# A change to a kernel

A Trainium2 kernel in raw Bass. Each change is traced through the code before it is run; then its result is given, and at the end why.

## The inputs

From the reference program:

~~~python
kernel_name = 'mk_decoder_postln_d1_seqx_r2_21c912'
~~~

The reference program's inputs, by name, type and shape:

~~~text
x: float32 [4, 2048, 512]
ctx_1024: float32 [4, 154, 512]
mask_Bx1x1xS2_ik0: int32 [4, 1, 1, 154]
L0_attn_W_qk: float32 [512, 512]
L0_attn_W_v: float32 [512, 512]
L0_attn_alibi_slope: float32 [1]
L0_xattn_Wv: float32 [512, 512]
L0_xattn_Wk: float32 [512, 512]
L0_xattn_Wq: float32 [512, 512]
L0_xattn_Wo: float32 [512, 512]
L0_ffn_Wv: float32 [512, 512]
L0_ffn_bv: float32 [512]
L0_ffn_Wg: float32 [8, 512]
L0_ffn_bg: float32 [8]
L0_ffn_Wp: float32 [8, 8, 512]
L0_ffn_alpha: float32 []
L0_ffn_g_r: float32 [8]
L0_ffn_b_r: float32 [8]
L0_ffn_g_c: float32 [8]
L0_ffn_b_c: float32 [8]
L0_ffn_W1: float32 [8, 32, 512]
L0_ffn_b1: float32 [8, 32]
L0_ffn_W2: float32 [8, 512, 32]
L0_ffn_b2: float32 [8, 512]
~~~

## The kernel

This version passes the check below. Parts that the changes do not touch are left out, as marked.

~~~python
from contextlib import ExitStack
import concourse.bass as bass
from concourse import mybir
P = 128
B, S, D = 4, 2048, 512
C = D // P
NT = S // P
CTX = 154
CREM = CTX - P
HEADS, DH = 16, 32
E, INNER, PV = 8, 32, 8
EPS = 1e-5
GW = E + E * PV + E * INNER
HP = 3 * P
VB = DH + 1
HALF = 8
NEG = -1.0e20
FROM_ONE = 1
# ... lines 19 to 25 left out
X = mybir.AxisListType.X
def product(pe, out, left, right, start, stop, skip=False):
    (lh, ll), (rh, rl) = left, right
    pe.matmul(out, ll, rh, start=start, stop=False, skip_group_check=skip)
    pe.matmul(out, lh, rl, start=False, stop=False, skip_group_check=skip)
    return pe.matmul(out, lh, rh, start=False, stop=stop, skip_group_check=skip)
class Chain:
    def __init__(self, engine, sem, per_pass, before=0):
        self.engine, self.sem, self.per_pass, self.n, self.before = engine, sem, per_pass, 0, before
    def link(self, ins, passes=0):
        self.n += 1
        ins.then_inc(self.sem, 1)
        self.engine.wait_ge(self.sem, passes * self.per_pass + self.before + self.n)
def context_part(nc, ctxT, wkT, wvT, mask, kT_d, vm_d, vr_d, mask_d):
    NB = B * CTX
    with ExitStack() as scope:
        def sb(name, shape, dt=F32):
            return scope.enter_context(nc.sbuf_tensor("ctx_" + name, shape, dt))
        def sem(name):
            return scope.enter_context(nc.semaphore(name))
        ctx_sb = sb("ctx_sb", [P, C, NB])
        wk = sb("wk", [P, C, D])
        wv = sb("wv", [P, C, D])
# ... lines 49 to 53 left out
        bank = [scope.enter_context(nc.psum_tensor(f"c_bank{i}", [P, 512], F32)) for i in range(8)]
# ... lines 55 to 57 left out
        v_full = sem("c_v_full")
# ... lines 59 to 65 left out
        def _(sp):
            sp.dma_start(ctx_sb[:], ctxT.rearrange("(c p) n -> p c n", p=P)).then_inc(loaded, 16)
            sp.dma_start(wk[:], wkT.rearrange("(c p) n -> p c n", p=P)).then_inc(loaded, 16)
            sp.dma_start(wv[:], wvT.rearrange("(c p) n -> p c n", p=P)).then_inc(loaded, 16)
# ... lines 70 to 75 left out
            sp.wait_ge(v_kept, B)
# ... lines 77 to 88 left out
        def _(pe):
            pe.wait_ge(loaded, 48)
            for c in range(C):
                for pair in range(2):
                    for e in range(C):
                        mm = pe.matmul(bank[2 * c + pair][:, 0:2 * CTX], wk[:, e, c * P:(c + 1) * P],
                                       ctx_sb[:, e, pair * 2 * CTX:(pair + 1) * 2 * CTX],
                                       start=(e == 0), stop=(e == C - 1))
                    mm.then_inc(k_full, 1)
            for b in range(B):
                for part, at, n in ((0, b * CTX, P), (1, b * CTX + P, CREM)):
                    pe.wait_ge(k_kept, b + 4 * part + 1)
                    for e in range(C):
                        mm = pe.matmul(bank[b + 4 * part][0:n, :], ctx_sb[:, e, at:at + n], wv[:, e, :],
                                       start=(e == 0), stop=(e == C - 1))
                mm.then_inc(v_full, 1)
        @block.scalar
        def _(act):
            for c in range(C):
                for pair in range(2):
                    act.wait_ge(k_full, 2 * c + pair + 1)
                    act.activation(kT[:, 2 * pair:2 * pair + 2, c, :],
                                   bank[2 * c + pair][:, 0:2 * CTX].rearrange("p (b n) -> p b n", b=2),
                                   ACT.Copy).then_inc(k_kept, 1)
        @block.vector
        def _(dve):
            dve.wait_ge(mask_loaded, 16)
            for copy in range(2):
                dve.tensor_scalar(mask_row[:, :, copy, :], mask_in[:], 0, NEG, ALU.is_equal, ALU.mult) \
                   .then_inc(mask_made, 1)
            dve.wait_ge(preset, 6)
            for b in range(B):
                dve.wait_ge(v_full, b + 1)
                for half in range(2):
                    dve.tensor_copy(
                        vm[:, b, half * HALF * VB:(half + 1) * HALF * VB].rearrange(
                            "p (r c v) -> p r c v", r=4, c=2)[:, :, :, 0:DH],
                        bank[b][:, half * 256:(half + 1) * 256].rearrange("p (c r d) -> p r c d", c=2, r=4))
                for j in range(4):
                    h0 = 4 * (j % 2) + j // 2
                    src = bank[4 + b][0:CREM, :].rearrange("p (a x) -> p a x", a=2)
                    for q in range(2):
                        last = dve.tensor_copy(
                            vr[32 * j:32 * j + CREM, b, :, j * VB:j * VB + DH].rearrange(
                                "p (a q) d -> p a q d", q=2)[:, :, q, :],
                            src[:, :, (h0 + 2 * q) * DH:(h0 + 2 * q + 1) * DH])
                last.then_inc(v_kept, 1)
def attention_part(nc, x_rows, xT_tiles, wqk_d, wvT_d, slope_d, x1_d):
# ... lines 137 to 162 stand in the diff
        def sem(name):
            return scope.enter_context(nc.semaphore(name))
        def split(name, shape):
            return sb(name + "_hi", shape, F32R), sb(name + "_lo", shape, F32R)
        xT = split("xT", [P, C, S])
        v = split("v", [P, NT, D])
        wqk = split("wqk", [P, C, D])
        wv = split("wv", [P, C, D])
        bias = sb("alibi", [P, S])
        probs = [sb(f"probs{i}", [P, S]) for i in range(2)]
        pT = [split(f"pT{i}", [P, 512]) for i in range(2)]
        qT = split("qT", [P, C, P])
        q_row = sb("q_row", [P, D])
        x_in = [sb(f"x_in{i}", [P, D]) for i in range(2)]
        res = [sb(f"res{i}", [P, D]) for i in range(2)]
        ident = sb("ident", [P, P])
        slope = sb("slope", [P, 1])
        chunk_max = sb("chunk_max", [P, 4])
        neg_max = sb("neg_max", [P, 2])
        row_sum = sb("row_sum", [P, 2])
        inv_sum = sb("inv_sum", [P, 1])
        stats = sb("stats", [P, 6])
        moments = sb("moments", [P, 2])
        spread = sb("spread", [P, 1])
        rstd = sb("rstd", [P, 1])
# ... lines 188 to 190 left out
        scores = [scope.enter_context(nc.psum_tensor(f"scores{i}", [P, 512], F32)) for i in range(4)]
        trp = [scope.enter_context(nc.psum_tensor(f"a_trp{i}", [P, 512], F32)) for i in range(2)]
        mmp = [scope.enter_context(nc.psum_tensor(f"a_mmp{i}", [P, 512], F32)) for i in range(2)]
        weight_in = sem("a_weight_in")
        weight_hi = sem("a_weight_hi")
        weight_lo = sem("a_weight_lo")
        slope_in = sem("a_slope_in")
        constants = sem("a_constants")
        x_in_full = [sem(f"a_x_in_full{i}") for i in range(2)]
        xT_hi = sem("a_xT_hi")
        xT_lo = sem("a_xT_lo")
        res_full = [sem(f"a_res_full{i}") for i in range(2)]
        stored = [sem(f"a_stored{i}") for i in range(2)]
        tr_full = sem("a_tr_full")
        tr_hi = sem("a_tr_hi")
        tr_free = [sem(f"a_tr_free{i}") for i in range(2)]
        v_full = sem("a_v_full")
        q_full = sem("a_q_full")
        v_hi = sem("a_v_hi")
        mm_free = [sem(f"a_mm_free{i}") for i in range(2)]
        s_full = sem("a_s_full")
        s_free = sem("a_s_free")
        max_ready = sem("a_max_ready")
        exp_done = sem("a_exp_done")
        pv_done = sem("a_pv_done")
        moments_ready = sem("a_moments_ready")
        spread_ready = sem("a_spread_ready")
        rstd_ready = sem("a_rstd_ready")
        x1_ready = sem("a_x1_ready")
# ... lines 220 to 229 stand in the diff
            sp.dma_start(stage[0], wqk_d.rearrange("(c p) n -> p c n", p=P)).then_inc(weight_in, 16)
            sp.wait_ge(weight_in, 16)
            sp.dma_start(stage[1], wvT_d.rearrange("(c p) n -> p c n", p=P)).then_inc(weight_in, 16)
            sp.dma_start(slope[:], slope_d.broadcast_to([P, 1])).then_inc(slope_in, 16)
            with sp.Fori(0, B) as b:
                for j in range(NT):
                    sp.wait_ge(xT_lo, b * NT + (FROM_ONE + max(j - 1, 0)))
                    sp.dma_start(x_in[j % 2][:], xT_tiles[bass.ds(b * NT + j, 1)].rearrange("a p n -> p (a n)")) \
                      .then_inc(x_in_full[j % 2], 16)
        @block.gpsimd
        def _(pool):
            pool.memset(ident[:], 0.0).then_inc(constants, 1)
            pool.wait_ge(constants, 1)
            pool.affine_select(out=ident[:], in_=ident[:], compare_op=ALU.not_equal, fill=1.0, base=0,
                               pattern=[[-1, P]], channel_multiplier=1).then_inc(constants, 1)
            pool.iota(bias[:], pattern=[[1, S]], base=-(S - P), channel_multiplier=-1,
                      allow_small_or_imprecise_dtypes=True).then_inc(constants, 1)
            pool.wait_ge(slope_in, 16)
            pool.wait_ge(constants, 3)
            pool.tensor_scalar(bias[:], bias[:], slope[:, 0:1], None, ALU.mult).then_inc(constants, 1)
            pool.wait_ge(constants, 4)
            pool.affine_select(out=bias[:], in_=bias[:], compare_op=ALU.is_ge, fill=CUT, base=S - P,
                               pattern=[[-1, S]], channel_multiplier=1).then_inc(constants, 1)
            pool.memset(minus_half[:], -0.5).then_inc(constants, 1)
            pool.memset(eps[:], EPS).then_inc(constants, 1)
            pool.wait_ge(constants, 7)
            for k, free in enumerate(stored):
                pool.dma_start(unused[:, k:k + 1], slope_d.broadcast_to([P, 1])).then_inc(free, 16)
            with pool.Fori(0, B) as b:
                for i in range(NT + 1):
                    if i < NT:
                        pool.wait_ge(stored[i % 2], 16 * (b * (NT // 2) + i // 2) + 16)
                        pool.sem_inc(passed, 1)
                        pool.dma_start(res[i % 2][:], x_rows[bass.ds(b * NT + i, 1)].rearrange("a p n -> p (a n)")) \
                            .then_inc(res_full[i % 2], 16)
                    if i > 0:
                        pool.wait_ge(moments_ready, b * NT + i)
                        pool.tensor_tensor(spread[:], moments[:, 1:2], eps[:], ALU.add).then_inc(spread_ready, 1)
                        pool.wait_ge(spread_ready, b * NT + i)
                        pool.tensor_tensor(rstd[:], spread[:], minus_half[:], ALU.pow).then_inc(rstd_ready, 1)
                        pool.wait_ge(x1_ready, b * NT + i)
                        pool.sem_inc(passed, 1)
                        pool.dma_start(x1_d[bass.ds(b * NT + i - 1, 1)].rearrange("a p n -> p (a n)"),
                                       res[(i - 1) % 2][:]).then_inc(stored[(i - 1) % 2], 16)
            for k in range(2):
# ... lines 275 to 308 stand in the diff
                        for c in range(C):
# ... lines 310 to 406 stand in the diff
                dve.wait_ge(weight_hi, w + 1)
                dve.tensor_tensor(pair[1][:], stage[w], pair[0][:].bitcast(F32), ALU.subtract).then_inc(weight_lo, 1)
            dve.wait_ge(weight_lo, 2)
# ... lines 410 to 432 stand in the diff
                        dve.sem_inc(passed, 1)
# ... lines 434 to 483 stand in the diff
    G = B * NT // T
    NH = 2 * T
    KINDS = {"Q": 1, "QA": 1, "QAM": 1, "QAMF": G - 3, "AMF": 1, "MF": 1, "F": 1}
    SCHEDULE = """
        scores.0 xq.2 x2T.0 exps.0 xq.3 ranks v.0 gate_exp x2T.1
        scores.1 pT.0.0 pT.0.1 v.1  pT.0.2 exps.1 vT.0 pv.0 weigh
        scores.2 pT.1.0 pT.1.1 gate.0 pT.1.2 exps.2 vT.1 pv.1 hT.0
        scores.3 pT.2.0 pT.2.1 w2.0 pT.2.2 oT.0 skip.0 exps.3 gate.1 hT.1 y.0 x2T.2 pv.2 wo.0
        scores.4 pT.3.0 pT.3.1 w2.1 pT.3.2 hT.2 skip.1 exps.4 x2.0 v.2 y.1 x2T.3 pv.3 vT.2
        scores.5 pT.4.0 pT.4.1 w2.2 pT.4.2 oT.1 skip.2 exps.5 gate.2 hT.3 y.2 pv.4 wo.1
        scores.6 pT.5.0 pT.5.1 v.3  pT.5.2 x1T.0 exps.6 x2.1 pv.5 x1T.1 vT.3
        scores.7 pT.6.0 pT.6.1 w2.3 pT.6.2 oT.2 skip.3 exps.7 x1T.2 y.3 pv.6 wo.2
        pT.7.0 pT.7.1 gate.3 pT.7.2 x1T.3 tanh x2.2 pv.7
        xq.0 oT.3 xq.1 moments wo.3 x2.3
    """
    STAGE = {step: stage for stage, steps in {
        "Q": "x1T xq.0 xq.1",
        "A": "xq.2 xq.3 scores exps pT pv oT wo x2",
        "M": "x2T v skip vT gate tanh moments",
        "F": "ranks gate_exp weigh hT w2 y"}.items() for step in steps.split()}
    def plan(kind):
        steps = [step for step in SCHEDULE.split()
                 if STAGE[step if step.startswith("xq") else step.split(".")[0]] in kind]
        return [(name, *map(int, at)) for name, *at in (step.split(".") for step in steps)]
    TRANSPOSES = ("x1T", "pT", "oT", "x2T", "vT", "hT")
    SPLIT = ("x1T", "oT", "x2T", "vT", "hT")
    PRODUCTS = ("xq", "pv", "wo", "v", "gate", "w2")
    PLANS = {kind: plan(kind) for kind in KINDS}
    uses = {ring: {kind: [s for s in plan if s[0] in names] for kind, plan in PLANS.items()}
            for ring, names in (("tr", TRANSPOSES), ("mm", PRODUCTS), ("hi", SPLIT))}
    def position(ring, kind, i, key, per=1):
        n, before = uses[ring][kind].index(key), 0
        for other, times in KINDS.items():
            if other == kind:
                break
            before += times * len(uses[ring][other])
        count = len(uses[ring][kind])
        assert per == 1 or (count % per == 0 and before % per == 0)
        fixed = before // per + n // per
        return i * (count // per) + fixed if KINDS[kind] > 1 else fixed
    def use(ring, kind, i, *key):
        return uses[ring][kind].index(key) % 2, position(ring, kind, i, key)
    def bank_use(ring, kind, i, *key):
        return uses[ring][kind].index(key) % 2, position(ring, kind, i, key, 2)
    with ExitStack() as scope:
        def sb(name, shape, dt=F32):
            return scope.enter_context(nc.sbuf_tensor("post_" + name, shape, dt))
        def sem(name):
            return scope.enter_context(nc.semaphore("p_" + name))
        def split(name, shape):
            return sb(name + "_hi", shape, F32R), sb(name + "_lo", shape, F32R)
        wq, wo, wv = (split(n, [P, C, D]) for n in ("wq", "wo", "wv"))
        wg = split("wg", [P, C, GW])
        w2 = split("w2", [P, 3, D])
# ... lines 538 to 542 left out
        x1 = sb("x1", [P, T, D])
        x1_res = [sb(f"x1_res{i}", [P, D]) for i in range(2)]
        x1T = split("x1T", [P, C, T * P])
        qT = sb("qT", [P, C, T * P])
        shifted = sb("shifted", [P, HALF, CTX])
        probs = [sb(f"probs{i}", [P, HALF * P]) for i in range(2)]
        probs_end = [sb(f"probs_end{i}", [P, HALF * 32]) for i in range(2)]
        pT = [sb(f"pT{i}", [P, HALF + 2, P]) for i in range(2)]
        o = sb("o", [P, D])
        oT = split("oT", [P, C, P])
        x2 = sb("x2", [P, T, D])
        x2T = split("x2T", [P, C, P])
        val = sb("val", [P, T, D])
# ... lines 556 to 566 left out
        before = sb("before", [P, E, E])
        ident = sb("ident", [P, P])
# ... lines 569 to 573 left out
        inv_sum = sb("inv_sum", [P, HALF])
        stats = sb("stats", [P, 6])
# ... lines 576 to 598 left out
        scores = scope.enter_context(nc.psum_tensor("p_scores", [P, 4, 512], F32))
        trp = [scope.enter_context(nc.psum_tensor(f"p_trp{i}", [P, 512], F32)) for i in range(2)]
        mmp = [scope.enter_context(nc.psum_tensor(f"p_mmp{i}", [P, 512], F32)) for i in range(2)]
        weight_in = sem("weight_in")
        weight_hi = sem("weight_hi")
        weight_lo = sem("weight_lo")
# ... lines 605 to 612 left out
        tr_full = sem("tr_full")
        tr_hi = sem("tr_hi")
        tr_free = [sem(f"tr_free{i}") for i in range(2)]
        mm_full = sem("mm_full")
        mm_free = [sem(f"mm_free{i}") for i in range(2)]
        q_out = sem("q_out")
        s_full = sem("s_full")
        s_out = sem("s_out")
        exp_done = sem("exp_done")
# ... lines 622 to 642 left out
        passed = sem("passed")
# ... lines 644 to 651 left out
        def high_taken(engine, kind, i, *key):
            engine.wait_ge(tr_hi, position("hi", kind, i, key) + 1)
        def product_out(engine, kind, i, *key):
            k, n = bank_use("mm", kind, i, *key)
            engine.wait_ge(mm_free[k], n + 1)
        def iterations(engine, body):
            body("Q", 0, None, None, None, 0)
            body("QA", 1, 0, None, None, 0)
            body("QAM", 2, 1, 0, None, 0)
            with engine.Fori(0, G - 3) as i:
                body("QAMF", i + 3, i + 2, i + 1, i, i)
            body("AMF", None, G - 1, G - 2, G - 3, 0)
            body("MF", None, None, G - 1, G - 2, 0)
            body("F", None, None, None, G - 1, 0)
        @block.sync
        def _(sp):
            for w, (_, dram, chunks) in enumerate(WEIGHTS):
                if w >= 2:
                    sp.wait_ge(weight_lo, w - 1)
                if w == 1:
                    for t, src in ((bv, bv_d), (bg, bg_d), (alpha, alpha_d)):
                        sp.dma_start(t[:], src.broadcast_to([P, src.shape[-1]])).then_inc(small_in, 16)
# ... lines 674 to 678 left out
            def load_x1(g):
                sp.dma_start(x1[:], x1_d[bass.ds(g * T, T)].rearrange("t p n -> p t n")).then_inc(x1_in, 16)
# ... lines 681 to 690 left out
            def body(a, last=False):
                if not last:
                    sp.wait_ge(s_full, a * NH + 1)
                    load_x1(a + 1)
                for t in range(T):
                    if t >= 2 or not isinstance(a, int) or a > 0:
                        sp.wait_ge(mo_a_ready, a * T + (t - 1))
                    sp.dma_start(x1_res[t % 2][:], x1_d[bass.ds(a * T + t, 1)].rearrange("a p n -> p (a n)")) \
                      .then_inc(x1_res_in[t % 2], 16)
                if not last:
                    sp.wait_ge(s_full, a * NH + NH)
                    load_keys(a + 1)
                    sp.wait_ge(mo_a_ready, a * T + T)
                    load_values(a + 1)
# ... lines 705 to 712 left out
        def _(pool):
            pool.memset(ident[:], 0.0).then_inc(constants, 1)
            pool.memset(before[:], 1.0).then_inc(constants, 1)
# ... lines 716 to 728 left out
            def body(kind, q, a, m, f, i):
                for what, *at in PLANS[kind]:
                    t = at[0] if at else 0
                    if what == "w2":
                        pool.wait_ge(mo_y_ready, f * T + t + 1)
                        k = t % 2
                        pool.tensor_tensor(spread_y[:, k:k + 1], mo_y[:, k, 1:2], eps[:], ALU.add) \
                            .then_inc(spread_y_ready, 1)
                        pool.wait_ge(spread_y_ready, f * T + t + 1)
                        pool.tensor_tensor(rstd_y[:, k:k + 1], spread_y[:, k:k + 1], minus_half[:, 0:1],
                                           ALU.pow).then_inc(rstd_y_ready, 1)
                    elif what == "y":
                        pool.wait_ge(y_ready, f * T + t + 1)
                        pool.sem_inc(passed, 1)
                        pool.dma_start(out_d[bass.ds(f * T + t, 1)].rearrange("a p n -> p (a n)"),
                                       y[t % 2][:]).then_inc(stored[t % 2], 16)
                    elif what == "gate":
                        pool.wait_ge(norm2_ready, m * T + t + 1)
                        pool.tensor_tensor(norm[:, t, :], norm2[:, t, :], plus_half[:], ALU.pow).then_inc(norm_ready, 1)
                    elif what == "skip":
                        product_out(pool, kind, i, "v", t)
                        if f is not None:
                            product_out(pool, kind, i, "w2", t)
                        pool.tensor_tensor(skip[:, t, :], val[:, t, :], x2[:, t, :], ALU.add).then_inc(skip_ready, 1)
                    elif what == "wo":
                        pool.wait_ge(mo_a_ready, a * T + t + 1)
                        pool.tensor_tensor(spread_a[:], mo_a[:, 1:2], eps[:], ALU.add).then_inc(spread_a_ready, 1)
                        pool.wait_ge(spread_a_ready, a * T + t + 1)
                        pool.tensor_tensor(rstd_a[:], spread_a[:], minus_half[:, 0:1], ALU.pow) \
                            .then_inc(rstd_a_ready, 1)
                    elif what == "moments":
                        pool.wait_ge(spread_g_ready, m + 1)
                        pool.tensor_tensor(rstd_g[:], spread_g[:], minus_half[:], ALU.pow).then_inc(rstd_g_ready, 1)
# ... lines 762 to 767 left out
        def _(pe):
            pe.wait_ge(constants, 11)
            def body(kind, q, a, m, f, i):
                def tr_bank(*key):
                    k, n = bank_use("tr", kind, i, *key)
                    pe.wait_ge(tr_free[k], n)
                    return trp[k]
                def mm_bank(*key):
                    k, n = bank_use("mm", kind, i, *key)
                    pe.wait_ge(mm_free[k], n)
                    return mmp[k]
                def tr_out(*key):
                    k, n = bank_use("tr", kind, i, *key)
                    pe.wait_ge(tr_free[k], n + 1)
                def q_ready(a, half):
                    pe.wait_ge(q_out, a * C + 2 * half + 2)
                def turn(src, chunks, *key):
                    out = tr_bank(*key)
                    for c in range(chunks):
                        last = pe.transpose(out[:, c * P:(c + 1) * P], src[:, c * P:(c + 1) * P], ident[:])
                    last.then_inc(tr_full, 1)
                def multiply(left, right, chunks, width, *key):
                    out = mm_bank(*key)
                    for c in range(chunks):
                        last = product(pe, out[:, 0:width], [h[:, c, :] for h in left], [h[:, c, :] for h in right],
                                       c == 0, c == chunks - 1)
                    last.then_inc(mm_full, 1)
                pe.wait_ge(weight_lo, {"Q": 1, "QA": 2, "QAM": 4}.get(kind, NW))
                for what, *numbers in PLANS[kind]:
# ... lines 797 to 801 left out
                    elif what == "xq":
# ... lines 803 to 806 left out
                        for c in range(C):
                            last = product(pe, out[:], [h[:, c, at * P:(at + 1) * P] for h in wq],
                                           [h[:, c, :] for h in x1T], c == 0, c == C - 1)
                        last.then_inc(mm_full, 1)
                    elif what == "scores":
# ... lines 812 to 821 left out
                        for c2 in range(2):
                            c = 2 * half + c2
                            for r in range(4):
                                rows = slice(32 * r, 32 * r + 32)
                                last = pe.matmul(scores[:, r, c2 * CTX:(c2 + 1) * CTX],
                                                 qT[rows, c, t * P:(t + 1) * P], kT[rows, c, :],
                                                 start=False, stop=True, skip_group_check=True)
                        last.then_inc(s_full, 1)
                    elif what == "pT":
                        k = part[0]
                        if k == 0:
                            pe.wait_ge(exp_done, a * (2 * NH) + (2 * at + 2))
# ... lines 834 to 838 left out
                        last.then_inc(tr_full, 1)
                    elif what == "pv":
# ... lines 841 to 857 left out
                        last.then_inc(mm_full, 1)
# ... lines 859 to 865 left out
                    elif what == "x2T":
                        pe.wait_ge(x2_ready, m * T + (FROM_ONE + at + 1))
# ... lines 868 to 892 left out
                def high(out, chunks, *key):
                    k, n = use("tr", kind, i, *key)
                    act.wait_ge(tr_full, n + 1)
                    act.activation(out, trp[k][:, 0:chunks * P].rearrange("p (c n) -> p c n", c=chunks),
                                   ACT.Copy).then_inc(tr_hi, 1)
# ... lines 898 to 957 left out
                def low(out, hi, chunks, what, at):
                    k, _ = use("tr", kind, i, what, at)
                    high_taken(dve, kind, i, what, at)
                    dve.tensor_tensor(out, trp[k][:, 0:chunks * P].rearrange("p (c n) -> p c n", c=chunks),
                                      hi.bitcast(F32), ALU.subtract).then_inc(tr_free[k], 1)
# ... lines 963 to 1116 left out
    def scratch(name, shape, dt=F32):
        return nc.dram_tensor(name, shape, dt, kind="Internal").ap()
# ... lines 1119 to 1122 left out
    x1 = scratch("x1", [B * NT, P, D])
# ... lines 1124 to 1165 left out
~~~

## The check

Each version is built for the chip and then run in the instruction-level simulator with its race detector on. The run must end, and the outputs must be finite and agree with the reference within bounds. A version can fail by a data race, a semaphore race, a deadlock, NaN or inf, wrong values, a read of memory that it has not written, or a refusal by the build. The simulator fills memory that was never written with NaN and refuses most reads of bytes that still belong to an earlier tile. The race detector takes semaphore waits and drains, with what follows from them, as order. Queue order serves between TensorE's matmuls and transposes, except in the row-tile case below; on another engine it does not order a compute instruction's write after an earlier compute instruction's read, whatever the distance. It also counts as data races, when nothing orders them, two engines on one PSUM bank and 32-partition quadrant, reads included; two matmuls from different row tiles of one tiling mode into one bank and quadrant; and two Pool instructions in which different Q7 cores both read or both write the same 16 partitions, the cores being counted from each operand's start partition. A wait on an engine's compute instruction covers its earlier compute instructions. Most reads of SBUF or PSUM bytes last written under another tensor's name are refused, padding included.

## Change 1, to the kernel above

~~~diff
--- before.py
+++ after.py
@@ -137,26 +137,50 @@
     NCH = [(i + 4) // 4 for i in range(NT)]
     CUM = [sum(NCH[:i]) for i in range(NT + 1)]
     ROWS = CUM[NT]
-    tr_of, mm_of = {}, {}
-    def tr(*key):
-        tr_of[key] = len(tr_of)
-    def mm(*key):
-        mm_of[key] = len(mm_of)
-    for j in range(NT):
-        mm("v", j)
-    mm("q", 0)
-    tr("q", 0)
-    for i in range(NT + 1):
-        if i + 1 < NT:
-            mm("q", i + 1)
-        if i > 0:
-            mm("o", i - 1)
-            for c in range(NCH[i - 1]):
-                tr("p", i - 1, c)
-        if i + 1 < NT:
-            tr("q", i + 1)
-    TR, MM = len(tr_of), len(mm_of)
-    assert TR % 2 == 0 and MM % 2 == 0
+    def step(name, *at, ahead=False):
+        return (name, ahead, *at)
+    def weighted(i, between):
+        n = NCH[i]
+        steps = [step("pT", i, 0)] + between[0]
+        for k in range(n):
+            steps += [step("pT", i, k + 1)] * (k + 1 < n) + [step("pv", i, k)]
+            steps += between[1] if k == 0 else between[2] if k == n - 2 else []
+        return steps + [step("out", i)]
+    LEAD = 3
+    PAIRS = (NT - 2) // 2
+    def loop_steps(more):
+        steps = []
+        for i in range(NT):
+            steps += [step("scores", i, k) for k in range(NCH[i])]
+            steps += [step("x1", i - 2)] * (i > 1)
+            splits = [step("xT", j) for j in (2 * i + LEAD, 2 * i + LEAD + 1) if j < NT]
+            vs = [[step("v", 2 * i + 1)], [step("v", 2 * i + 2)]] if i < PAIRS else [[], []]
+            if i == 0:
+                steps += [step("exps", 0), *splits, step("q", 1), *vs[0], step("qT", 1), *vs[1]]
+            elif i < NT - 1:
+                turned = [*vs[0], step("qT", i + 1), *vs[1]]
+                steps += weighted(i - 1, ([step("exps", i), *splits, step("q", i + 1)], turned, []))
+            else:
+                ahead = [[step("xT", j, ahead=True)] if more else [] for j in range(LEAD)]
+                steps += weighted(i - 1, ([step("exps", i), step("v", i), *ahead[0]], ahead[1], ahead[2]))
+        q, qT, v = ([step(name, 0, ahead=True)] * more for name in ("q", "qT", "v"))
+        return steps + weighted(NT - 1, (q, [step("x1", NT - 2), *qT], v)) + [step("x1", NT - 1)]
+    KINDS = {"first": 1, "loop": B - 1, "last": 1}
+    PLANS = {"first": [step("xT", j) for j in range(LEAD)] + [step("q", 0), step("v", 0), step("qT", 0)],
+             "loop": loop_steps(True), "last": loop_steps(False)}
+    uses = {"tr": {kind: [s for s in plan if s[0] in ("qT", "pT")] for kind, plan in PLANS.items()},
+            "mm": {kind: [s for s in plan if s[0] in ("q", "v") or (s[0] == "pv" and s[-1] == 0)]
+                   for kind, plan in PLANS.items()}}
+    def position(ring, kind, i, key, per=1):
+        before = sum(KINDS[other] * len(uses[ring][other]) for other in list(KINDS)[:list(KINDS).index(kind)])
+        count = len(uses[ring][kind])
+        n = before + uses[ring][kind].index(key)
+        if KINDS[kind] == 1:
+            return n // per
+        assert count % 2 == 0
+        return i * (count // per) + n // per
+    def bank_of(ring, kind, key):
+        return position(ring, kind, 0, key) % 2
     with ExitStack() as scope:
         def sb(name, shape, dt=F32):
             return scope.enter_context(nc.sbuf_tensor("attn_" + name, shape, dt))
@@ -220,10 +244,18 @@
         chain_sem = sem("a_chain")
         passed = sem("a_passed")
         block = scope.enter_context(nc.Block())
-        def tr_split(b, n):
-            return tr_free[n % 2], b * (TR // 2) + (FROM_ONE + n // 2 + 1)
-        def mm_out(b, n):
-            return mm_free[n % 2], b * (MM // 2) + (FROM_ONE + n // 2 + 1)
+        def iterations(engine, body):
+            body("first", 0, 0)
+            with engine.Fori(0, B - 1) as i:
+                body("loop", i, i)
+            body("last", B - 1, 0)
+        def taken(engine, ring, kind, i, key):
+            k = bank_of(ring, kind, key)
+            engine.wait_ge((tr_free if ring == "tr" else mm_free)[k], position(ring, kind, i, key, 2) + FROM_ONE)
+            return (trp if ring == "tr" else mmp)[k]
+        def out_of_bank(engine, ring, kind, i, key):
+            k = bank_of(ring, kind, key)
+            engine.wait_ge((tr_free if ring == "tr" else mm_free)[k], position(ring, kind, i, key, 2) + (FROM_ONE + 1))
         stage = [probs[i][:].rearrange("p (c n) -> p c n", c=C) for i in range(2)]
         @block.sync
         def _(sp):
@@ -275,34 +307,31 @@
                 pool.wait_ge(stored[k], 16 * B * NT // 2 + 16)
         @block.tensor
         def _(pe):
-            pe.wait_ge(weight_lo, 2)
+            pe.wait_ge(weight_lo, 1)
             pe.wait_ge(constants, 2)
             for free in (s_full, pv_done):
                 pe.sem_inc(free, FROM_ONE)
-            with pe.Fori(0, B) as b:
-                def tr_bank(*key):
-                    n = tr_of[key]
-                    pe.wait_ge(tr_free[n % 2], b * (TR // 2) + (FROM_ONE + n // 2))
-                    return trp[n % 2]
-                def mm_bank(*key):
-                    n = mm_of[key]
-                    pe.wait_ge(mm_free[n % 2], b * (MM // 2) + (FROM_ONE + n // 2))
-                    return mmp[n % 2]
-                def q_row_product(i):
-                    out = mm_bank("q", i)
-                    for c in range(C):
-                        last = product(pe, out[:], [t[:, c, i * P:(i + 1) * P] for t in xT],
-                                       [t[:, c, :] for t in wqk], c == 0, c == C - 1)
-                    last.then_inc(q_full, 1)
-                def q_transpose(i):
-                    pe.wait_ge(*mm_out(b, mm_of["q", i]))
-                    out = tr_bank("q", i)
-                    for c in range(C):
-                        last = pe.transpose(out[:, c * P:(c + 1) * P], q_row[:, c * P:(c + 1) * P], ident[:])
-                    last.then_inc(tr_full, 1)
-                def score_rows(i):
-                    pe.wait_ge(*tr_split(b, tr_of["q", i]))
-                    for k in range(NCH[i]):
+            def body(kind, batch, n):
+                for key in PLANS[kind]:
+                    what, ahead, i, *part = key
+                    b = batch + 1 if ahead else batch
+                    k = part[0] if part else 0
+                    if what == "q":
+                        pe.wait_ge(xT_lo, b * NT + (FROM_ONE + i + 1))
+                        out = taken(pe, "mm", kind, n, key)
+                        for c in range(C):
+                            last = product(pe, out[:], [t[:, c, i * P:(i + 1) * P] for t in xT],
+                                           [t[:, c, :] for t in wqk], c == 0, c == C - 1)
+                        last.then_inc(q_full, 1)
+                    elif what == "qT":
+                        out_of_bank(pe, "mm", kind, n, ("q", ahead, i))
+                        out = taken(pe, "tr", kind, n, key)
+                        for c in range(C):
+                            last = pe.transpose(out[:, c * P:(c + 1) * P], q_row[:, c * P:(c + 1) * P], ident[:])
+                        last.then_inc(tr_full, 1)
+                    elif what == "scores":
+                        if k == 0 and i > 0:
+                            out_of_bank(pe, "tr", kind, n, ("qT", False, i))
                         earlier = CUM[i - 1] + k + 1 if i > 0 and k < NCH[i - 1] else 0
                         pe.wait_ge(s_free, b * ROWS + (FROM_ONE + earlier))
                         w = min(512, (i + 1) * P - k * 512)
@@ -310,97 +339,75 @@
                             last = product(pe, scores[k][:, 0:w], [t[:, c, :] for t in qT],
                                            [t[:, c, k * 512:k * 512 + w] for t in xT], c == 0, c == C - 1)
                         last.then_inc(s_full, 1)
-                def probs_transpose(i, k):
-                    out = tr_bank("p", i, k)
-                    n = min(4, i + 1 - 4 * k)
-                    for t in range(n):
-                        at = (4 * k + t) * P
-                        last = pe.transpose(out[:, t * P:(t + 1) * P], probs[i % 2][:, at:at + P], ident[:])
-                    last.then_inc(tr_full, 1)
-                def values(i):
-                    pe.wait_ge(exp_done, b * NT + i + 1)
-                    out = mm_bank("o", i)
-                    probs_transpose(i, 0)
-                    for k in range(NCH[i]):
-                        if k + 1 < NCH[i]:
-                            probs_transpose(i, k + 1)
-                        pe.wait_ge(*tr_split(b, tr_of["p", i, k]))
-                        n = min(4, i + 1 - 4 * k)
-                        for t in range(n):
-                            last = product(pe, out[:], [h[:, t * P:(t + 1) * P] for h in pT[(CUM[i] + k) % 2]],
+                    elif what == "pT":
+                        pe.wait_ge(exp_done, b * NT + i + 1)
+                        out = taken(pe, "tr", kind, n, key)
+                        for t in range(min(4, i + 1 - 4 * k)):
+                            at = (4 * k + t) * P
+                            last = pe.transpose(out[:, t * P:(t + 1) * P], probs[i % 2][:, at:at + P], ident[:])
+                        last.then_inc(tr_full, 1)
+                    elif what == "pv":
+                        if k == 0:
+                            out_pv = taken(pe, "mm", kind, n, key)
+                            if i > 0:
+                                out_of_bank(pe, "mm", kind, n, ("v", False, i))
+                        out_of_bank(pe, "tr", kind, n, ("pT", False, i, k))
+                        for t in range(min(4, i + 1 - 4 * k)):
+                            last = product(pe, out_pv[:], [h[:, t * P:(t + 1) * P] for h in pT[(CUM[i] + k) % 2]],
                                            [h[:, 4 * k + t, :] for h in v], 4 * k + t == 0, 4 * k + t == i)
                         last.then_inc(pv_done, 1)
-                for j in range(NT):
-                    pe.wait_ge(xT_lo, b * NT + (FROM_ONE + j + 1))
-                    out = mm_bank("v", j)
-                    for c in range(C):
-                        last = product(pe, out[:], [t[:, c, j * P:(j + 1) * P] for t in xT],
-                                       [t[:, c, :] for t in wv], c == 0, c == C - 1)
-                    last.then_inc(v_full, 1)
-                q_row_product(0)
-                q_transpose(0)
-                for i in range(NT + 1):
-                    if i < NT:
-                        score_rows(i)
-                    if i + 1 < NT:
-                        q_row_product(i + 1)
-                    if i > 0:
-                        values(i - 1)
-                    if i + 1 < NT:
-                        q_transpose(i + 1)
-        def exps(act, b, i):
-            act.wait_ge(max_ready, b * NT + i + 1)
-            act.activation(probs[i % 2][:, 0:(i + 1) * P], probs[i % 2][:, 0:(i + 1) * P], ACT.Exp,
-                           bias=neg_max[:, i % 2:i % 2 + 1],
-                           accum_out=row_sum[:, i % 2:i % 2 + 1]).then_inc(exp_done, 1)
+                    elif what == "v":
+                        if kind == "first":
+                            pe.wait_ge(weight_lo, 2)
+                        pe.wait_ge(xT_lo, b * NT + (FROM_ONE + i + 1))
+                        out = taken(pe, "mm", kind, n, key)
+                        for c in range(C):
+                            last = product(pe, out[:], [t[:, c, i * P:(i + 1) * P] for t in xT],
+                                           [t[:, c, :] for t in wv], c == 0, c == C - 1)
+                        last.then_inc(v_full, 1)
+                if kind != "last":
+                    out_of_bank(pe, "tr", kind, n, ("qT", kind == "loop", 0))
+                    out_of_bank(pe, "mm", kind, n, ("v", kind == "loop", 0))
+            iterations(pe, body)
         @block.scalar
         def _(act):
             for w, pair in enumerate((wqk, wv)):
                 act.wait_ge(weight_in, 16 * (w + 1))
                 act.activation(pair[0][:], stage[w], ACT.Copy).then_inc(weight_hi, 1)
-            with act.Fori(0, B) as b:
-                def high(out, *key):
-                    n = tr_of[key]
-                    act.wait_ge(tr_full, b * TR + n + 1)
-                    w = out.shape[-1] if len(out.shape) == 2 else 512
-                    src = trp[n % 2][:, 0:w]
-                    if len(out.shape) == 3:
-                        src = src.rearrange("p (c n) -> p c n", c=C)
-                    act.activation(out, src, ACT.Copy).then_inc(tr_hi, 1)
-                def q_out(i):
-                    n = mm_of["q", i]
-                    act.wait_ge(q_full, b * NT + i + 1)
-                    act.activation(q_row[:], mmp[n % 2][:], ACT.Copy, scale=float(D) ** -0.5) \
-                       .then_inc(mm_free[n % 2], 1)
-                def v_high(j):
-                    n = mm_of["v", j]
-                    act.wait_ge(v_full, b * NT + j + 1)
-                    act.activation(v[0][:, j, :], mmp[n % 2][:], ACT.Copy).then_inc(v_hi, 1)
-                for j in range(NT):
-                    act.wait_ge(x_in_full[j % 2], 16 * (b * (NT // 2) + j // 2 + 1))
-                    act.wait_ge(s_full, b * ROWS + FROM_ONE)
-                    act.activation(xT[0][:, :, j * P:(j + 1) * P], x_in[j % 2][:].rearrange("p (c n) -> p c n", c=C),
-                                   ACT.Copy).then_inc(xT_hi, 1)
-                    if j > 0:
-                        v_high(j - 1)
-                v_high(NT - 1)
-                q_out(0)
-                high(qT[0][:], "q", 0)
-                for i in range(NT + 1):
-                    if i + 1 < NT:
-                        q_out(i + 1)
-                    if i > 0:
-                        for k in range(NCH[i - 1]):
-                            m = CUM[i - 1] + k
-                            act.wait_ge(pv_done, b * ROWS + (FROM_ONE + max(m - 1, 0)))
-                            w = min(512, i * P - k * 512)
-                            high(pT[m % 2][0][:, 0:w], "p", i - 1, k)
-                            if k == 0 and i < NT:
-                                exps(act, b, i)
-                    elif i < NT:
-                        exps(act, b, i)
-                    if i + 1 < NT:
-                        high(qT[0][:], "q", i + 1)
+            def body(kind, batch, n):
+                for key in PLANS[kind]:
+                    what, ahead, i, *part = key
+                    b = batch + 1 if ahead else batch
+                    if what == "xT":
+                        act.wait_ge(x_in_full[i % 2], 16 * (b * (NT // 2) + i // 2 + 1))
+                        act.wait_ge(s_full, b * ROWS + FROM_ONE)
+                        act.activation(xT[0][:, :, i * P:(i + 1) * P], x_in[i % 2][:].rearrange("p (c n) -> p c n", c=C),
+                                       ACT.Copy).then_inc(xT_hi, 1)
+                    elif what == "v":
+                        act.wait_ge(v_full, b * NT + i + 1)
+                        act.activation(v[0][:, i, :], mmp[bank_of("mm", kind, key)][:], ACT.Copy).then_inc(v_hi, 1)
+                    elif what == "q":
+                        act.wait_ge(q_full, b * NT + i + 1)
+                        k = bank_of("mm", kind, key)
+                        act.activation(q_row[:], mmp[k][:], ACT.Copy, scale=float(D) ** -0.5).then_inc(mm_free[k], 1)
+                    elif what == "qT":
+                        act.wait_ge(tr_full, position("tr", kind, n, key) + 1)
+                        act.activation(qT[0][:], trp[bank_of("tr", kind, key)][:].rearrange("p (c n) -> p c n", c=C),
+                                       ACT.Copy).then_inc(tr_hi, 1)
+                    elif what == "pT":
+                        k = part[0]
+                        m = CUM[i] + k
+                        act.wait_ge(pv_done, b * ROWS + (FROM_ONE + max(m - 1, 0)))
+                        act.wait_ge(tr_full, position("tr", kind, n, key) + 1)
+                        w = min(512, (i + 1) * P - k * 512)
+                        act.activation(pT[m % 2][0][:, 0:w], trp[bank_of("tr", kind, key)][:, 0:w], ACT.Copy) \
+                           .then_inc(tr_hi, 1)
+                    elif what == "exps":
+                        act.wait_ge(max_ready, b * NT + i + 1)
+                        act.activation(probs[i % 2][:, 0:(i + 1) * P], probs[i % 2][:, 0:(i + 1) * P], ACT.Exp,
+                                       bias=neg_max[:, i % 2:i % 2 + 1],
+                                       accum_out=row_sum[:, i % 2:i % 2 + 1]).then_inc(exp_done, 1)
+            iterations(act, body)
         @block.vector
         def _(dve):
             for w, pair in enumerate((wqk, wv)):
@@ -410,23 +417,36 @@
             dve.wait_ge(constants, 7)
             for free in (*tr_free, *mm_free, s_free, xT_lo):
                 dve.sem_inc(free, FROM_ONE)
-            with dve.Fori(0, B) as b:
+            def body(kind, batch, n):
                 chain = Chain(dve, chain_sem, NT * 2)
-                def low(pair_lo, pair_hi, *key):
-                    n = tr_of[key]
-                    dve.wait_ge(tr_hi, b * TR + n + 1)
-                    w = pair_lo.shape[-1] if len(pair_lo.shape) == 2 else 512
-                    src = trp[n % 2][:, 0:w]
-                    if len(pair_lo.shape) == 3:
-                        src = src.rearrange("p (c n) -> p c n", c=C)
-                    dve.tensor_tensor(pair_lo, src, pair_hi.bitcast(F32), ALU.subtract).then_inc(tr_free[n % 2], 1)
-                def v_low(j):
-                    n = mm_of["v", j]
-                    dve.wait_ge(v_hi, b * NT + j + 1)
-                    dve.tensor_tensor(v[1][:, j, :], mmp[n % 2][:], v[0][:, j, :].bitcast(F32), ALU.subtract) \
-                       .then_inc(mm_free[n % 2], 1)
-                def biased(i):
-                    for k in range(NCH[i]):
+                for key in PLANS[kind]:
+                    what, ahead, i, *part = key
+                    b = batch + 1 if ahead else batch
+                    r = res[i % 2]
+                    if what == "xT":
+                        dve.wait_ge(xT_hi, b * NT + i + 1)
+                        dve.tensor_tensor(xT[1][:, :, i * P:(i + 1) * P],
+                                          x_in[i % 2][:].rearrange("p (c n) -> p c n", c=C),
+                                          xT[0][:, :, i * P:(i + 1) * P].bitcast(F32), ALU.subtract).then_inc(xT_lo, 1)
+                    elif what == "v":
+                        k = bank_of("mm", kind, key)
+                        dve.wait_ge(v_hi, b * NT + i + 1)
+                        dve.tensor_tensor(v[1][:, i, :], mmp[k][:], v[0][:, i, :].bitcast(F32), ALU.subtract) \
+                           .then_inc(mm_free[k], 1)
+                    elif what == "qT":
+                        k = bank_of("tr", kind, key)
+                        dve.wait_ge(tr_hi, position("tr", kind, n, key) + 1)
+                        dve.tensor_tensor(qT[1][:], trp[k][:].rearrange("p (c n) -> p c n", c=C),
+                                          qT[0][:].bitcast(F32), ALU.subtract).then_inc(tr_free[k], 1)
+                    elif what == "pT":
+                        k = bank_of("tr", kind, key)
+                        pT_hi, pT_lo = pT[(CUM[i] + part[0]) % 2]
+                        w = min(512, (i + 1) * P - part[0] * 512)
+                        dve.wait_ge(tr_hi, position("tr", kind, n, key) + 1)
+                        dve.tensor_tensor(pT_lo[:, 0:w], trp[k][:, 0:w], pT_hi[:, 0:w].bitcast(F32),
+                                          ALU.subtract).then_inc(tr_free[k], 1)
+                    elif what == "scores":
+                        k = part[0]
                         w = min(512, (i + 1) * P - k * 512)
                         at = S - (i + 1) * P + k * 512
                         dve.wait_ge(s_full, b * ROWS + (FROM_ONE + CUM[i] + k + 1))
@@ -434,50 +454,27 @@
                         dve.tensor_tensor_reduce(probs[i % 2][:, k * 512:k * 512 + w], scores[k][:, 0:w],
                                                  bias[:, at:at + w], 1.0, CUT, ALU.add, ALU.max,
                                                  chunk_max[:, k:k + 1]).then_inc(s_free, 1)
-                    dve.wait_ge(s_free, b * ROWS + (FROM_ONE + CUM[i + 1]))
-                    dve.tensor_reduce(neg_max[:, i % 2:i % 2 + 1], chunk_max[:, 0:NCH[i]], X, ALU.max,
-                                      negate=True).then_inc(max_ready, 1)
-                def finish(i):
-                    r = res[i % 2]
-                    n = mm_of["o", i]
-                    chain.link(dve.reciprocal(inv_sum[:], row_sum[:, i % 2:i % 2 + 1]), b)
-                    dve.wait_ge(res_full[i % 2], 16 * (b * (NT // 2) + i // 2 + 1))
-                    dve.wait_ge(pv_done, b * ROWS + (FROM_ONE + CUM[i + 1]))
-                    dve.scalar_tensor_tensor(r[:], mmp[n % 2][:], inv_sum[:, 0:1], r[:],
-                                             ALU.mult, ALU.add).then_inc(mm_free[n % 2], 1)
-                    dve.wait_ge(*mm_out(b, n))
-                    chain.link(dve.bn_stats(stats[:], r[:]), b)
-                    dve.sem_inc(passed, 1)
-                    dve.bn_aggr(moments[:], stats[:]).then_inc(moments_ready, 1)
-                def normalise(i):
-                    r = res[i % 2]
-                    dve.wait_ge(rstd_ready, b * NT + i + 1)
-                    dve.tensor_scalar(r[:], r[:], moments[:, 0:1], rstd[:, 0:1],
-                                      ALU.subtract, ALU.mult).then_inc(x1_ready, 1)
-                for j in range(NT):
-                    dve.wait_ge(xT_hi, b * NT + j + 1)
-                    dve.tensor_tensor(xT[1][:, :, j * P:(j + 1) * P], x_in[j % 2][:].rearrange("p (c n) -> p c n", c=C),
-                                      xT[0][:, :, j * P:(j + 1) * P].bitcast(F32), ALU.subtract).then_inc(xT_lo, 1)
-                    if j > 0:
-                        v_low(j - 1)
-                v_low(NT - 1)
-                low(qT[1][:], qT[0][:], "q", 0)
-                for i in range(NT + 1):
-                    if i < NT:
-                        biased(i)
-                    if i > 1:
-                        normalise(i - 2)
-                    if i > 0:
-                        for k in range(NCH[i - 1]):
-                            m = CUM[i - 1] + k
-                            w = min(512, i * P - k * 512)
-                            low(pT[m % 2][1][:, 0:w], pT[m % 2][0][:, 0:w], "p", i - 1, k)
-                    if i + 1 < NT:
-                        low(qT[1][:], qT[0][:], "q", i + 1)
-                    if i > 0:
-                        finish(i - 1)
-                normalise(NT - 1)
-                assert chain.n == chain.per_pass
+                        if k == NCH[i] - 1:
+                            dve.wait_ge(s_free, b * ROWS + (FROM_ONE + CUM[i + 1]))
+                            dve.tensor_reduce(neg_max[:, i % 2:i % 2 + 1], chunk_max[:, 0:NCH[i]], X, ALU.max,
+                                              negate=True).then_inc(max_ready, 1)
+                    elif what == "out":
+                        k = bank_of("mm", kind, ("pv", False, i, 0))
+                        chain.link(dve.reciprocal(inv_sum[:], row_sum[:, i % 2:i % 2 + 1]), b)
+                        dve.wait_ge(res_full[i % 2], 16 * (b * (NT // 2) + i // 2 + 1))
+                        dve.wait_ge(pv_done, b * ROWS + (FROM_ONE + CUM[i + 1]))
+                        dve.scalar_tensor_tensor(r[:], mmp[k][:], inv_sum[:, 0:1], r[:],
+                                                 ALU.mult, ALU.add).then_inc(mm_free[k], 1)
+                        out_of_bank(dve, "mm", kind, n, ("pv", False, i, 0))
+                        chain.link(dve.bn_stats(stats[:], r[:]), b)
+                        dve.sem_inc(passed, 1)
+                        dve.bn_aggr(moments[:], stats[:]).then_inc(moments_ready, 1)
+                    elif what == "x1":
+                        dve.wait_ge(rstd_ready, b * NT + i + 1)
+                        dve.tensor_scalar(r[:], r[:], moments[:, 0:1], rstd[:, 0:1],
+                                          ALU.subtract, ALU.mult).then_inc(x1_ready, 1)
+                assert chain.n in (0, chain.per_pass)
+            iterations(dve, body)
 def post_part(nc, x1_d, kT_d, vm_d, vr_d, mask_d, wq_d, wo_d, wv_d, bv_d, wg_d, bg_d, w2_d, alpha_d,
               gain_d, shift_d, out_d):
     T = 4
~~~

### Trace

1. Diff hunks in order.
- Hunk 1 replaces the `tr_of`/`mm_of` tables by `PLANS` for three kinds ("first", "loop", "last"), `uses`, `position` and `bank_of`, for the rings `trp`/`tr_free` and `mmp`/`mm_free`.
- Hunk 2 replaces `tr_split`/`mm_out` by `iterations`, `taken` and `out_of_bank`.
- Hunk 3 (PE): first wait becomes `weight_lo` 1; the body walks the plan; v products are spread through the rows; q, qT, v and xT of the next batch run ahead.
- Hunk 4 (PE end, ACT): pT, pv, v; ACT walks the same plan for `xT`, `v`, `q`, `qT`, `pT`, `exps`.
- Hunks 5 and 6 (DVE): same plan for `xT`, `v`, `qT`, `pT`, `scores`, `out`, `x1`.

2. Plan by hand. NT = 16; NCH is 1 for rows 0-3, 2 for 4-7, 3 for 8-11, 4 for 12-15; ROWS = 40; PAIRS = 7.
- "first": xT0 xT1 xT2 q0 v0 qT0.
- "loop", i = 0: scores(0,0), exps0, xT3, xT4, q1, v1, qT1, v2.
- i = 1: scores(1,0), pT(0,0), exps1, xT5, xT6, q2, pv(0,0), v3, qT2, v4, out0.
- i = 15: scores(15,0..3), x1 13, then row 14 with exps15, v15 and the ahead xT0-xT2; then row 15 with ahead q0, qT0, v0; then x1 15.
xT ends at i = 6 with xT15; v13 and v14 come there too, and v15 at i = 15. Every tile appears once.

3. Ring arithmetic. mm: "first" has 2 uses, "loop" 16 q + 16 v + 16 pv = 48, "last" 46. tr: 1, 16 + 40 = 56, 55. In "loop", `i * (count // per) + n // per` with n = before + index gives the number of earlier uses of that bank: tr index 0 is global 1, bank 1, 0 earlier uses; the last trip adds 2 * 28. "last" starts at 1 + 168 = 169 for tr and 2 + 144 = 146 for mm. The counts are even, so banks keep their parity across trips. The arithmetic holds.

4. Can the early weight wait expose wv? The PE starts at `weight_lo` 1, enough for wqk, since the DVE makes w = 0 first. v0 has `if kind == "first": pe.wait_ge(weight_lo, 2)`. The staging buffers are `probs`; DVE waits `weight_lo` 2 before its body, and ACT's reads precede through `weight_hi`. Closed by those waits.

5. Does ahead xT0 overwrite columns still read by scores(15,k)? ACT waits `s_full, b * ROWS + FROM_ONE` with b = batch + 1, thus 41 after batch 0, which needs all 40 score products. The DVE low half waits `xT_hi`, behind ACT. Refill of `x_in[j % 2]` waits for `xT_lo` of tile j - 2. Sound.

6. Does ahead v0 overwrite v[0] under row 15? It follows pv(15,2) on the PE; pv(15,3) reads only tiles 12-15. ACT writes after `v_full`, and the PE's matmuls complete in program order by the Trainium skill's TensorE page. No overlap remains.

7. Are v tiles ready for pv? pv(i,0) waits for the bank release of v i, done by the DVE after its low halves of earlier tiles; v0 is awaited at the end of the preceding body. qT for scores(0,0) is awaited there as well. `q_row` is rewritten only after `q_full` of a product queued behind the previous transposes.

8. Small DVE state. `chunk_max` of row i is rewritten after the reduce of row i - 1: exps(i-1) waits `max_ready`, ACT then does qT(i), and the DVE waits `tr_hi` for it. `stats` and `moments`: x1(i-1) precedes out(i), and `chain.link` waits on the DVE's own later instructions. The chain count is 16 * 2 = 32 = `per_pass`, or 0 in "first", so the assertion holds.

9. mm banks while a pv product is outstanding. Global uses: q0 g0, v0 g1, q1 g2, v1 g3, v2 g4, q2 g5, pv(0,0) g6, v3 g7, v4 g8. Banks by parity: g6 and g8 are both bank 0. Question: who releases bank 0 after g6, and does that come before v4 on each engine?
- The PE at v4 calls `taken`: `position(ring, kind, i, key, 2) + FROM_ONE` = 8 // 2 + 1 = 5, so it waits `mm_free[0]` >= 5.
- Increments of `mm_free[0]`: 1 from `dve.sem_inc(free, FROM_ONE)`, q0 and q1 from ACT, v2 from the DVE: total 4. The fifth is pv(0,0)'s.
- That one is only in the DVE's "out" step: `dve.scalar_tensor_tensor(r[:], mmp[k][:], ...).then_inc(mm_free[k], 1)`.

10. DVE order at i = 1: scores(1,0), pT(0,0), xT5, xT6, v3, qT2, v4, out0 (q and pv are no steps for it). At v4 it waits `v_hi, b * NT + i + 1` = 5. The fifth `v_hi` comes from ACT's v4, which waits `v_full` >= 5, the increment of the PE's v4 product. The PE's v4 waits `mm_free[0]` >= 5, which needs out0, queued on the DVE behind v4. Could another engine raise `mm_free[0]`? ACT's q increments go by bank, and the next q, q3 at i = 2, follows v4 in both the PE and ACT plans. The cycle is closed: PE v4 -> DVE out0 -> DVE v4 -> ACT v4 -> PE v4.

11. Check of step 9 against the code that builds the plan: `turned = [*vs[0], step("qT", i + 1), *vs[1]]` is `between[1]`, added right after pv(i-1,0), before `step("out", i)`. With n = 1 nothing else intervenes. `uses["mm"]` counts both v steps, so v(2i+1) takes the other bank and v(2i+2) returns to pv's own. No dependence on timing exists.

12. Everything before that point, the "first" body and row 0, makes progress: v2 (g4) waits `mm_free[0]` >= 3, met by the initial 1, q0 and q1; pv(0,0) waits 4, met by v2; v3 (g7) waits `mm_free[1]` >= 4, met by 1, v0, v1 and q2. So the stop is reached in the first trip.

13. Weighing: reuse of `xT`, `v`, `q_row`, `qT` and the statistics is ordered as far as the printed lines show, and no shape or space grows. The certain fault is the wait cycle over `mmp[0]` at v4, met in batch 0, on every schedule. The forecast is that the kernel hangs there.

Verdict before the run: it deadlocks (chance of passing: 3 in 100).

### Result

The version deadlocked.

~~~text
DeadlockException: Deadlock detected!
simulate(): machine quiescent with 34 timeline(s) still parked — deadlock:
  core 0 I-12495: parked on SemWait { wait: SyncWait { sync_type: semaphore, id: 117, ant_name: Some("a_xT_lo"), wait_mode: sem_ge_reg, wait_value: None, wait_reg: Some("SP_tmp_317") }, receive_overhead_ns: 0 }
  core 0 I-425: parked on SemWait { wait: SyncWait { sync_type: semaphore, id: 136, ant_name: Some("a_moments_ready"), wait_mode: sem_ge_reg, wait_value: None, wait_reg: Some("Pool_tmp_417") }, receive_overhead_ns: 35 }
  core 0 I-4606: parked on SemWait { wait: SyncWait { sync_type: semaphore, id: 126, ant_name: Some("a_v_full"), wait_mode: sem_ge_reg, wait_value: None, wait_reg: Some("Activation_tmp_4603") }, receive_overhead_ns: 8 }
  core 0 I-5479: parked on SemWait { wait: SyncWait { sync_type: semaphore, id: 128, ant_name: Some("a_v_hi"), wait_mode: sem_ge_reg, wait_value: None, wait_reg: Some("DVE_tmp_5435") }, receive_overhead_ns: 7 }
  core 0 I-913: parked on SemWait { wait: SyncWait { sync_type: semaphore, id: 129, ant_name: Some("a_mm_free0"), wait_mode: sem_ge_reg, wait_value: None, wait_reg: Some("PE_tmp_910") }, receive_overhead_ns: 29 }
[cut]
~~~

## Trying a fix

Steps 9 to 11 found this: I-913 is the PE parked on `a_mm_free0` at v4, I-4606 ACT on `a_v_full`, I-5479 the DVE on `a_v_hi`; the message is cut. At most one `mmp` use may separate `pv` from `out`, so v(2i+1) moves ahead of `pv`.

~~~diff
--- before.py
+++ after.py
@@ -159,6 +159,6 @@
                 steps += [step("exps", 0), *splits, step("q", 1), *vs[0], step("qT", 1), *vs[1]]
             elif i < NT - 1:
-                turned = [*vs[0], step("qT", i + 1), *vs[1]]
-                steps += weighted(i - 1, ([step("exps", i), *splits, step("q", i + 1)], turned, []))
+                turned = [step("qT", i + 1), *vs[1]]
+                steps += weighted(i - 1, ([step("exps", i), *splits, step("q", i + 1), *vs[0]], turned, []))
             else:
                 ahead = [[step("xT", j, ahead=True)] if more else [] for j in range(LEAD)]
~~~

The ring order becomes q2 g5, v3 g6, pv(0,0) g7, v4 g8, so v4 waits for v3 and q3 for pv(0,0), whose `out` precedes on the DVE every step that depends on q3. Rows 4 and 5, with two chunks, gain the same order. Counts stay 48 and 46, and no space grows. Row 15 already had only v0 after its pv. The remaining risk is a race that the early stop hid. Chance of passing: 88 in 100.

The patched version passed the check.

The run confirms that no wait cycle remains in any of the four batches and that no race showed behind it; a chip was not tried. The patch cures the fault, since on the DVE the release of each pv bank now precedes every step that depends on it. It gives up v(2i+1) as work between `pv` and the `qT` transposes; v(2i+2) stays between `qT` and `out`. The printed plan shows no other place to mend.

## Why change 1 failed

The rule comes from the code: on one in-order queue, an increment behind a wait that needs it never happens. On a two-bank ring, the release of a use must stand, on the queue that makes it, ahead of any step that depends on the use two places later.

Before the change, the v products all came ahead of the rows, and no step ahead of `finish(i - 1)` on the DVE depended on an `mmp` use later than "o" of that row. The Trainium skill's page on debugging hangs lists unsatisfiable semaphore waits as a cause, so a chip would hang too (not run).

The trace in hindsight. The forecast before the first run was right. Steps 9 and 10 decided it, and step 11 tied it to the plan.

Step 8's words "`chain.link` waits on the DVE's own later instructions" hold only if "later" means later than x1(i-1): `link` attaches the increment to `ins`, the instruction just issued, and then waits for that same increment, which also covers x1(i-1).

The recounted figures hold: 40 score chunks, 48 and 46 mm uses, 56 and 55 tr uses, ring starts 169 and 146, `s_full` 41, 32 chain links. The trace named no second fault. The first run stopped before the ahead steps of steps 5 and 6; the patched version ran them and passed, which agrees with those steps.

To carry over. When work that takes a bank from a two-bank ring is interleaved into another stream, find the instruction that frees the use two places earlier. Check that the freeing engine's own queue has it before any step that waits for the new use.
